# A change to a kernel

A Trainium2 kernel in raw Bass. Each change is traced through the code before it is run; then its result is given, and at the end why.

## The inputs

The reference program's inputs, by name, type and shape:

~~~text
L0_attn_x: float32 [2, 1024, 128]
L0_attn_miu_x: float32 [1, 1, 128]
L0_attn_lambda_: float32 [5, 1, 1, 128]
L0_attn_A_lora: float32 [128, 160]
L0_attn_B_lora: float32 [5, 32, 128]
L0_attn_td_miu: float32 [1, 1, 128]
L0_attn_td_A: float32 [128, 64]
L0_attn_td_B: float32 [64, 128]
L0_attn_u: float32 [2, 64]
L0_attn_Wr: float32 [128, 128]
L0_attn_Wk: float32 [128, 128]
L0_attn_Wv: float32 [128, 128]
L0_attn_Wg: float32 [128, 128]
L0_attn_Wo: float32 [128, 128]
L0_attn_gn_gamma: float32 [128]
L0_attn_gn_beta: float32 [128]
L0_ffn_router_w: float32 [128, 16]
L0_ffn_w1: float32 [16, 128, 256]
L0_ffn_b1: float32 [16, 256]
L0_ffn_w2: float32 [16, 256, 128]
L0_ffn_b2: float32 [16, 128]
L0_c: float32 [2, 128]
L0_wmod: float32 [128, 768]
L1_attn_Wq: float32 [128, 512]
L1_attn_Wk: float32 [128, 512]
L1_attn_Wv: float32 [128, 512]
L1_attn_Wo: float32 [512, 128]
L1_ffn_gate_w: float32 [8, 128]
L1_ffn_w1: float32 [8, 128, 704]
L1_ffn_w2: float32 [8, 704, 128]
L1_ffn_w3: float32 [8, 128, 704]
L1_c: float32 [2, 128]
L1_wmod: float32 [128, 768]
~~~

## The kernel

This version passes the check below. Parts that the changes do not touch are left out, as marked.

~~~python
from contextlib import ExitStack
import numpy as np
import concourse.bass as bass
from concourse import mybir
F32 = mybir.dt.float32
I32 = mybir.dt.int32
U32 = mybir.dt.uint32
ALU = mybir.AluOpType
ACT = mybir.ActivationFunctionType
AX = mybir.AxisListType
P = 128
BATCH, SEQ, C = 2, 1024, 128
CHUNKS = SEQ // P
TILES = BATCH * CHUNKS
LN_EPS = 1e-5
RW_HEADS, RW_DIM = 2, 64
LORA = 32
MIXES = 5
TD_RANK = 64
LEAF = 32
GN_EPS = 1e-5 * RW_HEADS
LEVELS = 7
# ... lines 23 to 25 left out
USED_ROWS = OVER0 + EXTRA0 * P
# ... lines 27 to 51 left out
def shape_constants():
# ... lines 53 to 77 left out
    at, cols = {}, 0
    for name, a in parts.items():
        at[name] = (cols, cols + a.shape[1])
        cols += a.shape[1]
    return at, np.concatenate([np.asarray(a, np.float32) for a in parts.values()], axis=1)
CONST_AT, _ = shape_constants()
CONST_COLS = max(b for _, b in CONST_AT.values())
def bass_adaln_stack(nc, t, out):
    ctx = ExitStack()
    with ctx:
        def sb(name, shape, dt=F32):
            return ctx.enter_context(nc.sbuf_tensor(name, shape, dt))
        def sem(name):
            return ctx.enter_context(nc.semaphore(name))
# ... lines 92 to 96 left out
        x_bc = x_sb[:, :, :].rearrange("p (b c) n -> p b c n", b=BATCH)
        eps_pow = sb("eps_pow", [P, 16])
        mod_col = sb("mod_col", [P, 2, 4, BATCH])
        mod_row = sb("mod_row", [P, 2, 2, BATCH, C])
        sbw = sb("sbw", [P, 2, 2, BATCH, C])
        quad = ctx.enter_context(nc.psum_tensor("quad", [P, 4, 512], F32))
        bank = [quad[:, i, :] for i in range(4)]
        bank.append(None)
        pair = ctx.enter_context(nc.psum_tensor("pair", [P, 1024], F32))
        bank[4] = ctx.enter_context(nc.psum_tensor("bank6", [P, 512], F32))
# ... lines 107 to 115 left out
        t["moe0_slots"] = nc.dram_tensor("moe0_slots", (SLOTS, PAY0), F32, kind="Internal").ap()
# ... lines 117 to 166 left out
def rwkv_phase(nc, t, const, x_sb, x_bc, eps_pow, mod_col, mod_row, bank, pair, cst, W0T, mv, rstd, W1, s_w1, s_w2,
               sbw_all, h_all, blank, s_fill, router, s_router, gate, s_gate1, wall, s_wall, mx, oh, idf, ends,
               slot, s_sent):
    with ExitStack() as ctx:
        def sb(name, shape, dt=F32):
            return ctx.enter_context(nc.sbuf_tensor(name, shape, dt))
        def sem(name):
            return nc.alloc_semaphore(name)
# ... lines 175 to 186 left out
        s_rows, s_clamp, s_sbw, s_set = sem("s_rows"), sem("s_clamp"), sem("s_sbw"), sem("s_set")
        s_stat, s_var, s_rstd = sem("s_stat"), sem("s_var"), sem("s_rstd")
        sbw = sbw_all[:, 0]
# ... lines 190 to 195 left out
        N = BATCH * P
        lamb, miu, td_miu, bonus, gamma, beta = (W0T[n] for n in ("lamb", "miu", "td_miu", "bonus", "gamma", "beta"))
        a_lora, b_pad, b_last, td_a, td_b, wT = (W0T[n] for n in ("a_lora", "b_pad", "b_last", "td_a", "td_b", "wT"))
        xn = sb("xn", [P, BATCH, C])
        hT = sb("hT", [P, BATCH, P + 1])
# ... lines 201 to 204 left out
        xx = sb("xx", [P, MIXES, BATCH, P])
        tw = sb("tw", [TD_RANK, N])
        ew = sb("ew", [P, N])
        rl1 = [sb(f"rl{m}", [P, N]) for m in range(1, LEVELS + 1)]
        kl1 = [sb(f"kl{m}", [P, N]) for m in range(1, LEVELS + 1)]
        tot1 = [sb(f"tot{m}", [P, N >> m]) for m in range(1, LEVELS + 1)]
# ... lines 211 to 215 left out
        vs = [sb(f"v_sb{q}", [P, BATCH, C]) for q in range(2)]
        eg = sb("eg", [P, N])
        gT = sb("gT", [P, N])
        leafs = sb("leafs", [P, 4, LEAF])
        att = sb("att", [P, 4, P])
# ... lines 221 to 228 stand in the diff
        s_zero = sem("s_zero")
        s_xn = sem("s_xn")
        s_carry, s_shift = sem("s_carry"), sem("s_shift")
        s_xt = sem("s_xt")
        s_ht = sem("s_ht")
        s_dxa = sem("s_dxa")
        s_xm = sem("s_xm")
        s_lora = sem("s_lora")
# ... lines 237 to 243 stand in the diff
        s_ew = sem("s_ew")
        s_evac = sem("s_evac")
        s_diag = sem("s_diag")
# ... lines 247 to 251 left out
        s_leaf = sem("s_leaf")
        s_att = sem("s_att")
        s_off = sem("s_off")
        s_ktT = sem("s_ktT")
        s_ktm = sem("s_ktm")
        s_kv = sem("s_kv")
        s_cross = sem("s_cross")
        s_state = sem("s_state")
        s_gn = sem("s_gn")
        s_grs = sem("s_grs")
        s_yn = sem("s_yn")
        s_zt = sem("s_zt")
        s_z = sem("s_z")
        s_zg = sem("s_zg")
        s_o = sem("s_o")
# ... lines 267 to 272 stand in the diff
        nmv = sb("nmv", [P, BATCH, 2])
        nrstd = sb("nrstd", [P, BATCH])
        hTr = sb("r_hT", [P, BATCH, P])
# ... lines 276 to 295 left out
        s_nst, s_nrstd, s_nmod = sem("s_nst"), sem("s_nrstd"), sem("s_nmod")
        block = ctx.enter_context(nc.Block())
        flat = "p b n -> p (b n)"
# ... lines 299 to 307 left out
        def _(sp):
            sp.dma_start(cT[:, :, :], t["c_cols"]).then_inc(s_c, 16)
            x_rows = t["L0_attn_x"].rearrange("b (c p) n -> p b c n", p=P)
            sp.dma_start(x_bc[:, :, 0, :], x_rows[:, :, 0, :]).then_inc(s_x0, 16)
# ... lines 312 to 315 left out
            for b in range(BATCH):
                sp.dma_start(x_bc[:, b, 1:, :], x_rows[:, b, 1:, :]).then_inc(s_x, 16)
# ... lines 318 to 328 left out
            sp.wait_ge(s_set, 3)
# ... lines 330 to 361 left out
        def _(dve):
# ... lines 363 to 374 left out
            def input_statistics(c0, c1):
                for b in range(BATCH):
                    for c in range(c0, c1):
                        dve.bn_stats(stats_bc[:, b, c, :], x_bc[:, b, c, :]).then_inc(s_stat, 1)
                dve.wait_ge(s_stat, BATCH * c1)
                for b in range(BATCH):
                    for c in range(c0, c1):
                        dve.bn_aggr(mv_bc[:, b, c, :], stats_bc[:, b, c, :]).then_inc(s_var, 1)
            def columns(layer):
                dve.wait_ge(s_cols, layer + 1)
                cols = bank[3][:, layer * 4:(layer + 1) * 4].rearrange("p (n b) -> p n b", n=2)
                for n in range(2):
                    dve.tensor_scalar(mod_col[:, layer, n, :], cols[:, n, :], float(n), None, ALU.add).then_inc(s_colv, 1)
# ... lines 388 to 406 left out
            def carry(n):
                dve.tensor_copy(hT[:, :, 0:1], hT[:, :, P:P + 1]).then_inc(s_carry, 1)
            def norm(n):
                dve.wait_ge(s_rstd, 2)
                for b in range(BATCH):
                    dve.tensor_scalar(xn[:, b, :], x_bc[:, b, bass.ds(n, 1), :],
                                      mv[:, bass.ds(n + b * CHUNKS, 1), 0:1], rstd[:, bass.ds(n + b * CHUNKS, 1)],
                                      ALU.subtract, ALU.mult).then_inc(s_xn, 1)
# ... lines 415 to 420 left out
            def mix(n):
                if n == 0:
                    dve.wait_ge(s_w0["mix"], 16 * 3)
                for f in range(MIXES):
                    if f == 0:
                        dve.wait_ge(s_mix, n + 1)
                    dve.scalar_tensor_tensor(out=xx[:, f], in0=mixed(f).rearrange("p (b n) -> p b n", b=BATCH), scalar=lamb[:, f:f + 1], in1=dxa[:, :, :],
                                             op0=ALU.add, op1=ALU.mult).then_inc(s_scaled, 1)
# ... lines 429 to 431 left out
            def front():
# ... lines 433 to 441 left out
                mix(0)
# ... lines 443 to 447 left out
                dve.wait_ge(s_const, 16)
                dve.wait_ge(s_sbw, 4)
                dve.wait_ge(s_clamp, 8)
# ... lines 451 to 456 stand in the diff
                dve.nop(nofuse=True)
                for u in range(4):
                    dve.bn_aggr(gmv[:, u, :], gst[:, u, :]).then_inc(s_gn, 1)
            def normalise(n, q):
                dve.wait_ge(s_grs, n * 2 + 2)
                for u in range(4):
                    dve.tensor_scalar(yn[:, u // 2, (u % 2) * RW_DIM:(u % 2 + 1) * RW_DIM], y[:, u, :], gmv[:, u, 0:1],
                                      grs[:, u:u + 1], ALU.subtract, ALU.mult).then_inc(s_yn, 1)
            def output(n, q):
                dve.wait_ge(s_o, n + 1)
                dve.wait_ge(s_iter, n + 1)
# ... lines 468 to 473 stand in the diff
                    dve.bn_stats(nst[:, b, :], x_bc[:, b, bass.ds(n, 1), :]).then_inc(s_nst, 1)
                dve.wait_ge(s_nst, n * 4 + 2)
                dve.nop(nofuse=True)
                for b in range(BATCH):
                    dve.bn_aggr(nmv[:, b, :], nst[:, b, :]).then_inc(s_nst, 1)
                dve.wait_ge(s_nst, n * 4 + 4)
                for b in range(BATCH):
# ... lines 481 to 487 stand in the diff
                    dve.scalar_tensor_tensor(out=hn, in0=hn, scalar=nrstd[:, b:b + 1], in1=sbw[:, 0, b:b + 1, :],
                                             op0=ALU.mult, op1=ALU.add).then_inc(s_nmod, 1)
            def span(k):
                a, b = BATCHES[k]
                return range(a * BATCH, b * BATCH), slice(a * BATCH, b * BATCH), (b - a) * BATCH
# ... lines 493 to 497 left out
            def chosen(k, tiles):
                for c in tiles:
                    if k < 2:
                        dve.wait_ge(s_rlg, c // BATCH + 1)
                    else:
                        dve.wait_ge(s_rlog, c // BATCH + 1)
                    dve.max(mx_bc[:, c % BATCH, c // BATCH, :], source(k, c)).then_inc(s_rmx, 1)
                for c in tiles:
                    dve.wait_ge(s_rmx, c + 1)
                    dve.max_index(idx[:, c, :], mx_bc[:, c % BATCH, c // BATCH, :], source(k, c)).then_inc(s_ridx, 1)
            def one_hot(k):
                tiles, at, count = span(k)
                dve.wait_ge(s_ridx, at.stop + k)
                dve.tensor_copy(idf[:, at], idx[:, at, 0]).then_inc(s_ridx, 1)
                dve.wait_ge(s_ridx, at.stop + k + 1)
                dve.tensor_tensor(oh[:, at, :], cst("iota16")[:, None, :].to_broadcast([P, count, E0]),
                                  idf[:, at, None].to_broadcast([P, count, E0]), ALU.is_equal).then_inc(s_roh, 1)
            def keep_ranks():
                dve.wait_ge(s_rank, 1)
                dve.tensor_copy(kept[:, :, :], bank[3][:, 0:WIDEST * E0].rearrange("p (c e) -> p c e", e=E0))\
                    .then_inc(s_kept, 1)
# ... lines 519 to 522 left out
            def place_of(k):
                new_tiles(k)
                new_places(k)
            def new_tiles(k):
# ... lines 527 to 529 left out
                here = slice(0, count + 1)
# ... lines 531 to 535 left out
                dve.scalar_tensor_tensor(out=new_i[:, :], in0=ranked[:, count, :], scalar=float(P), in1=full_k[:, :],
                                         op0=ALU.add, op1=ALU.subtract).then_inc(s_place, 1)
# ... lines 538 to 549 left out
            def new_places(k):
                tiles, at, count = span(k)
                ranked = ranked_of(k)
                here = slice(0, count + 1)
# ... lines 554 to 557 left out
                dve.tensor_tensor(target[:, here, :], shift[:, here, :], ranked, ALU.add).then_inc(s_place, 1)
# ... lines 559 to 572 left out
            def leaf_mask(m):
                mask = cst("leaf")[:, m * LEAF:(m + 1) * LEAF].bitcast(U32)
                return mask[:, None, :].to_broadcast([P, 4, LEAF])
            def step(i, q, prepare, tail):
                rl, kl, tot = rls[q], kls[q], tots[q]
# ... lines 578 to 585 stand in the diff
                        dve.wait_ge(s_r, i * LEVELS + m)
                        dve.wait_ge(s_rc, i * 2 * LEVELS + 2 * m)
                    tp = per(tot[m], m)
# ... lines 589 to 606 stand in the diff
                        if tail:
                            output(i - 1, 1 - q)
                if prepare:
                    mix(i + 1)
                if i == 0:
                    input_statistics(*REST)
# ... lines 613 to 633 stand in the diff
                    one_hot(0)
# ... lines 635 to 648 stand in the diff
            def place_last_but_one(n, q):
                place_of(2)
                next_of(2)
            def route_last(n, q):
                chosen(3, range(14, 16))
                one_hot(3)
                place_of(3)
            steps(dve, front, step, (statistics, last_but_one, normalise, place_last_but_one, output, moe_input,
                                     route_last))
        @block.gpsimd
        def _(pool):
            pool.sem_inc(s_iter, 1)
            def difference(n):
# ... lines 662 to 671 stand in the diff
                pool.tensor_scalar(rstd_bc[:, :, c0:c1], mv_bc[:, :, c0:c1, 1], LN_EPS, None, ALU.add).then_inc(s_rstd, 1)
                pool.wait_ge(s_rstd, count + 1)
                pool.tensor_tensor(rstd_bc[:, :, c0:c1], rstd_bc[:, :, c0:c1], eps_bc[:, :, c0:c1], ALU.pow)\
                    .then_inc(s_rstd, 1)
# ... lines 676 to 682 left out
            def front():
                pool.memset(eps_pow[:, :], -0.5).then_inc(s_set, 1)
                pool.memset(blank[:, :, :], 0.0).then_inc(s_set, 1)
                pool.wait_ge(s_set, 2)
                deviations(*FIRST)
                difference(0)
                deviations(*NEXT)
# ... lines 690 to 702 stand in the diff
                pool.tensor_tensor(zT[:, :, :], zT[:, :, :], gT[:, :].rearrange("p (b n) -> p b n", b=BATCH),
                                   ALU.mult).then_inc(s_zg, 1)
            def add(n, q):
                pool.wait_ge(s_gated, n + 1)
                pool.tensor_tensor(x_bc[:, :, bass.ds(n, 1), :], x_bc[:, :, bass.ds(n, 1), :],
                                   gated[:, :, None, :], ALU.add).then_inc(s_iter, 1)
            def moe_deviation(n, q):
# ... lines 710 to 716 stand in the diff
                a, b = BATCHES[k]
                pool.wait_ge(s_place, k * 10 + 10)
                pool.tensor_copy(slot_bc[:, :, a:b].rearrange("p b c -> p c b"), place_cb[:, a:b, :]).then_inc(s_slot, 1)
# ... lines 720 to 727 left out
            def step(i, q, prepare, tail):
                kl, tot = kls[q], tots[q]
                start(pool, i)
                for m in lv:
                    if m:
                        pool.wait_ge(s_tot, i * LEVELS + m)
                        pool.wait_ge(s_k, i * LEVELS + m)
                        pool.wait_ge(s_rc, i * 2 * LEVELS + 2 * m)
                    pool.tensor_tensor(halves(kl[m + 1], m)[:, :, 0], halves(kl[m], m)[:, :, 0],
                                       per(tot[m], m)[:, :, 1:2].to_broadcast([P, N >> (m + 1), 1 << m]),
# ... lines 738 to 755 stand in the diff
                    send(range(0, 6))
            def send_first(n, q):
                send(range(6, 8))
# ... lines 759 to 769 left out
            steps(pool, front, step, (send_first, deviation, send_second, gated_heads, send_third, add, moe_deviation,
                                      send_last))
            pool.wait_ge(s_iter, CHUNKS + 1)
        @block.scalar
        def _(act):
# ... lines 775 to 802 left out
            def lora_tanh(n):
                act.wait_ge(s_lora, n + 1)
                act.activation(lh[:, :], bank[1][:, 0:N], ACT.Tanh).then_inc(s_lh, 1)
                rows = slice(3 * LORA, 4 * LORA)
                act.activation(lh4[rows, :], bank[1][rows, N:2 * N], ACT.Tanh).then_inc(s_lh, 1)
            def decay_tanh(n):
                act.wait_ge(s_td, n * 2 + 1)
                act.activation(tw[:, :], bank[1][0:TD_RANK, 0:N], ACT.Tanh).then_inc(s_tw, 1)
# ... lines 811 to 815 left out
            def take_decay_r_g(n, q):
                if n == 0:
                    act.wait_ge(s_w0["project"], 16 * 4)
                act.wait_ge(s_td, n * 2 + 2)
# ... lines 820 to 834 left out
            def scale_heads(n, q):
                act.wait_ge(s_zt, n + 1)
                act.activation(zT[:, :, :], bank[4][:, N:2 * N].rearrange("p (b n) -> p b n", b=BATCH), ACT.Identity,
                               bias=beta[:, 0:1], scale=gamma[:, 0:1]).then_inc(s_z, 1)
            def take_logits(n):
                act.wait_ge(s_rlog, n + 1)
                act.activation(lg[:, n * BATCH:(n + 1) * BATCH, :],
                               bank[2][:, 256:256 + BATCH * E0].rearrange("p (b e) -> p b e", b=BATCH),
                               ACT.Copy).then_inc(s_rlg, 1)
            def take_h(n):
                act.wait_ge(s_rxt, n + 1)
                act.activation(hTr[:, :, :], bank[2][:, 0:N].rearrange("p (b n) -> p b n", b=BATCH),
                               ACT.Copy).then_inc(s_rht, 1)
            def step(i, q, prepare, tail):
                rl, kl = rls[q], kls[q]
                start(act, i)
                for m in lv:
                    if m:
                        act.wait_ge(s_r, i * LEVELS + m)
                        act.wait_ge(s_k, i * LEVELS + m)
                        act.wait_ge(s_rc, i * 2 * LEVELS + 2 * m)
                    act.activation(halves(rl[m + 1], m)[:, :, 0], halves(rl[m], m)[:, :, 0],
                                   ACT.Copy).then_inc(s_rc, 1)
                    act.activation(halves(kl[m + 1], m)[:, :, 1], halves(kl[m], m)[:, :, 1],
# ... lines 859 to 872 stand in the diff
                        doubled(i, q, kls, kd, 0)
                if prepare:
                    act.wait_ge(s_ktT, i + 1)
                    act.activation(ktm[:, :, :], bank[4][:, 0:N].rearrange("p (b n) -> p b n", b=BATCH),
                                   ACT.Copy).then_inc(s_ktm, 1)
# ... lines 878 to 880 left out
                act.wait_ge(s_leaf, i * 5 + 5)
                act.activation(att[0:64, :, 64:128], scores[0:64, :, 160:224], ACT.Copy).then_inc(s_off, 1)
                act.activation(att[0:32, :, 32:64], scores[0:32, :, 224:256], ACT.Copy).then_inc(s_off, 1)
                act.activation(att[64:96, :, 96:128], scores[64:96, :, 224:256], ACT.Copy).then_inc(s_off, 1)
                if prepare:
# ... lines 886 to 894 left out
        def _(pe):
# ... lines 896 to 902 left out
            def rows(layer, parts, out):
# ... lines 904 to 914 left out
            def lora(n):
                pe.wait_ge(s_xm, n + 1)
                pe.matmul(bank[1][:, 0:N], a_lora[:, 0:P], xm[:, :, :].rearrange(flat), start=True, stop=True)
                pe.matmul(bank[1][3 * LORA:4 * LORA, N:2 * N], a_lora[:, P:P + LORA], xm[:, :, :].rearrange(flat),
                          start=True, stop=True, tile_position=(0, 3 * LORA)).then_inc(s_lora, 1)
            def mix(n):
                pe.wait_ge(s_lh, n * 2 + 2)
                if not isinstance(n, int) or n:
                    pe.wait_ge(s_gate, n)
                for f in range(4):
                    rows = slice(f * LORA, (f + 1) * LORA)
                    pe.matmul(mixed(f), b_pad[rows, f, :], lh[rows, :], start=True, stop=True,
                              tile_position=(f * LORA, 0))
# ... lines 928 to 950 stand in the diff
                pe.wait_ge(s_ident, 16)
                columns(0)
                keep_busy(2)
                transpose_x(0)
                rows(0, (2, 5), pair[:, 0:512])
                rows(0, (3, 4), bank[4])
# ... lines 957 to 959 left out
                pe.wait_ge(s_w0["mix"], 16 * 3)
                pe.wait_ge(s_colv, 4)
                mix(0)
# ... lines 963 to 968 stand in the diff
            def leaf_scores(slot, k_op, r_op):
                for u in range(4):
                    h, b = u // 2, u % 2
                    rows = slice(h * RW_DIM, (h + 1) * RW_DIM)
                    for k in range(4):
                        cols = slice(b * P + k * LEAF, b * P + (k + 1) * LEAF)
                        pe.matmul(pair[k * LEAF:(k + 1) * LEAF, u * 256 + slot * LEAF:u * 256 + (slot + 1) * LEAF],
                                  k_op[rows, cols], r_op[rows, cols], start=True, stop=True,
                                  tile_position=(h * RW_DIM, k * LEAF))
            def transpose_heads(n, q):
                pe.wait_ge(s_yn, n * 4 + 4)
                for b in range(BATCH):
                    last = pe.transpose(bank[4][:, N + b * P:N + (b + 1) * P], yn[:, b, :], cst("ident"))
                last.then_inc(s_zt, 1)
# ... lines 983 to 990 left out
            def transpose_h(n):
                pe.wait_ge(s_nmod, n * 4 + 4)
                for b in range(BATCH):
                    last = pe.transpose(bank[2][:, b * P:(b + 1) * P], h_bc[:, b, n, :], cst("ident"))
                last.then_inc(s_rxt, 1)
            def logits(n):
                pe.wait_ge(s_router, 16)
                pe.wait_ge(s_rht, n + 1)
                for b in range(BATCH):
                    last = pe.matmul(bank[2][:, 256 + b * E0:256 + (b + 1) * E0], hTr[:, b, :], router[:, :], start=True,
                                     stop=True)
                last.then_inc(s_rlog, 1)
# ... lines 1003 to 1005 left out
            def first_rows(k):
                out, first, count, wide = blocks(k)
                if k == 0:
                    pe.wait_ge(s_const, 16)
                    rows = cst("first16")
                else:
                    pe.wait_ge(s_place, k * 10 - 2)
                    rows = target[:, blocks(k - 1)[2], :]
                pe.matmul(out[:, 0:wide * E0], cst("ident"), rows[:, None, :].to_broadcast([P, wide, E0]), start=True,
                          stop=False, skip_group_check=True)
            def ranks(k):
                out, first, count, wide = blocks(k)
                pe.wait_ge(s_roh, k + 1)
                pe.matmul(out[:, 0:count * E0], cst("before"), oh[:, first:first + count, :].rearrange("p c e -> p (c e)"),
                          start=False, stop=True, skip_group_check=True)
                for n in range(count):
                    last = pe.matmul(out[:, (n + 1) * E0:wide * E0], cst("ones"),
                                     oh[:, first + n:first + n + 1, :].to_broadcast([P, wide - 1 - n, E0]), start=False,
                                     stop=True, skip_group_check=True)
                last.then_inc(s_rank, 1)
            def step(i, q, prepare, tail):
                rl, kl, v_sb = rls[q], kls[q], vs[q]
                keep_busy(5 if tail else 2)
# ... lines 1029 to 1036 stand in the diff
                    pe.wait_ge(s_r, i * LEVELS + m)
                    pe.wait_ge(s_k, i * LEVELS + m)
# ... lines 1039 to 1057 stand in the diff
                if i == CHUNKS - 2:
                    pe.wait_ge(s_kept, 1)
                if prepare:
                    mix(i + 1)
                pe.wait_ge(s_diag, i * 4 + 4)
                pe.nop(nofuse=True)
                leaf_scores(0, kd, rd)
                pe.wait_ge(s_r, i * LEVELS + 6)
                pe.wait_ge(s_k, i * LEVELS + 6)
                pe.wait_ge(s_rc, i * 2 * LEVELS + 12)
                pe.nop(nofuse=True)
                for b in range(BATCH):
                    for k in (0, 2):
                        s0 = b * P + k * LEAF
                        for h in range(RW_HEADS):
                            rows, at = slice(h * RW_DIM, (h + 1) * RW_DIM), (h * BATCH + b) * 256
                            pe.matmul(pair[k * LEAF:(k + 1) * LEAF, at + 224:at + 256],
                                      kl[5][rows, s0:s0 + LEAF], rl[5][rows, s0 + LEAF:s0 + 2 * LEAF], start=True,
                                      stop=True, tile_position=(h * RW_DIM, k * LEAF))
                for b in range(BATCH):
                    for h in range(RW_HEADS):
                        rows, at = slice(h * RW_DIM, (h + 1) * RW_DIM), (h * BATCH + b) * 256
                        last = pe.matmul(pair[0:64, at + 160:at + 224], kl[6][rows, b * P:b * P + 64],
                                         rl[6][rows, b * P + 64:b * P + 128], start=True, stop=True,
                                         tile_position=(h * RW_DIM, 0))
                last.then_inc(s_leafmm, 1)
                pe.wait_ge(s_k, i * LEVELS + 7)
                pe.wait_ge(s_r, i * LEVELS + 7)
                pe.wait_ge(s_rc, i * 2 * LEVELS + 14)
                if tail:
                    pe.wait_ge(s_gated, i)
                if prepare:
# ... lines 1090 to 1122 stand in the diff
                first_rows(2)
                logits(n - 1)
                keep_busy(2, 3)
                ranks(2)
# ... lines 1127 to 1133 left out
                logits(n)
# ... lines 1135 to 1141 left out
def expert_phase(nc, t, const, bank, cst, wall, s_wall, h_all, ends, s_sent, mx, gate,
                 gate_rows, s_gate, yt, weight, slot, s_back):
    with ExitStack() as ctx:
        def sb(name, shape, dt=F32):
            return ctx.enter_context(nc.sbuf_tensor(name, shape, dt))
        def sem(name):
            return nc.alloc_semaphore(name)
# ... lines 1149 to 1176 left out
        def _(sp):
            rows = t["moe0_slots"][0:USED_ROWS, :].rearrange("(e p) n -> p e n", p=P)
# ... lines 1179 to 1182 left out
            def store(a, b):
                sp.wait_ge(e_y, b)
                sp.dma_start(rows[:, a:b, :], yg[:, a:b, :]).then_inc(s_out, 16)
            sp.wait_ge(s_sent, 16 * TILES)
            for g, (a, b) in enumerate(LOADS):
                sp.dma_start(xg[:, a:b, :], rows[:, a:b, :]).then_inc(s_x[g], 16)
            for g, (a, b) in enumerate(OVER):
                sp.dma_start(xg[:, E0 + a:E0 + b, :], rows[:, E0 + a:E0 + b, :]).then_inc(s_x[len(LOADS) + g], 16)
# ... lines 1191 to 1283 left out
def layer1_phase(nc, t, const, x_sb, x_bc, eps_pow, sbw, mod_col, mod_row, quad, bank, pair, cst, hT_all, W, s_w1, s_w2,
                 s_fill, gate_rows, yt, weight, slot0, s_back, wall, h_all, out):
    with ExitStack() as ctx:
        def sb(name, shape, dt=F32):
            return ctx.enter_context(nc.sbuf_tensor(name, shape, dt))
        def sem(name):
            return nc.alloc_semaphore(name)
# ... lines 1291 to 1293 left out
        D = HL_DIM
        H = range(HPG)
        J = range(GROUPS)
        hT = [sb(f"h_hT{b}", [P, P]) for b in range(BATCH)]
# ... lines 1298 to 1316 left out
        nst = sb("g_st", [P, BATCH, 6])
# ... lines 1318 to 1330 left out
        place_of = sb("g_place_of", [P, BATCH * 2])
# ... lines 1332 to 1350 left out
        here = sb("g_here", [1, TABLE1])
# ... lines 1352 to 1379 left out
        NT, NB = ALL1, 3
# ... lines 1381 to 1407 left out
        def live(i, k, d, last=UNITS):
# ... lines 1409 to 1456 left out
        def _(pe):
# ... lines 1458 to 1473 left out
            def project(i, k):
# ... lines 1475 to 1477 left out
                cols = slice(j * P, (j + 1) * P)
# ... lines 1479 to 1531 left out
            def from_states(i, k):
# ... lines 1533 to 1542 left out
                for part in range(2):
                    if live(i, k, 0):
                        for h in H:
                            pe.matmul(left[head(h), part * P:(part + 1) * P],
                                      states[k][head(h), (0 if part else 2 * D):(D if part else 3 * D)],
                                      qk[k][head(h), 1 - part, :], start=(part == 0), stop=False,
                                      tile_position=(h * D, h * D), skip_group_check=True)
# ... lines 1550 to 1562 left out
            def from_chunk(i, k):
# ... lines 1564 to 1573 left out
                if live(i, k, -2):
# ... lines 1575 to 1578 left out
                    for h in H:
                        last = pe.matmul(right[head(beside(h)), 0:P], kg[q][:, 1, head(h)], old[:, h, 0:P],
                                         start=False, stop=True, tile_position=(0, beside(h) * D),
                                         skip_group_check=True)
                if live(i, k, -2, LAST):
# ... lines 1584 to 1587 left out
                    for h in H:
                        last = pe.matmul(right[head(h), P + 2 * D:P + 3 * D], kqt[q][:, 1, head(h)],
                                         vt[q][:, head(h)], start=False, stop=True, tile_position=(0, h * D),
                                         skip_group_check=True)
# ... lines 1592 to 1621 left out
            def turn(n):
# ... lines 1623 to 1627 left out
                for k in range(halves(n)):
                    rows = xg[n % NB][:, k, 0:C] if n < TILES1 else pays[(CHUNKS - 1) % 2][:, k, 0, 0:C]
# ... lines 1630 to 1646 left out
            def down(n):
# ... lines 1648 to 1651 left out
                for k in range(halves(n)):
                    if n:
                        pe.wait_ge(f_y, before(n - 1) + min(k + 1, halves(n - 1)))
                    cols = slice(k * P, (k + 1) * P)
# ... lines 1656 to 1755 left out
        def _(dve):
# ... lines 1757 to 1796 left out
            def normalise(m):
                dve.wait_ge(r_st, m * 4 + 4)
                for b in range(BATCH):
                    dve.scalar_tensor_tensor(out=hn[:, b, None, :], in0=x_bc[:, b, bass.ds(m, 1), :],
                                             scalar=nmv[:, b, 0:1], in1=sbw[:, 1, b:b + 1, :], op0=ALU.subtract,
                                             op1=ALU.mult).then_inc(r_mod, 1)
                dve.wait_ge(r_mod, m * 2 + 2)
                dve.wait_ge(r_rstd, m * 2 + 2)
                if m >= 2:
                    dve.wait_ge(r_sent[m % 2], m // 2 * 64)
                for b in range(BATCH):
                    dve.scalar_tensor_tensor(out=pays[m % 2][:, b, 0, 0:C], in0=hn[:, b, :], scalar=nrstd[:, b:b + 1],
                                             in1=sbw[:, 0, b, :], op0=ALU.mult, op1=ALU.add).then_inc(r_h, 1)
            def logits(m):
                dve.wait_ge(r_gl, m * 2 + 2)
                for b in range(BATCH):
                    dve.tensor_reduce(lg[:, b, 0:E], gprod[:, b, :, :], AX.X, ALU.add).then_inc(r_lg, 1)
# ... lines 1814 to 2057 left out
        def _(pool):
# ... lines 2059 to 2075 left out
            def deviation(m):
                pool.wait_ge(r_st, m * 4 + 4)
                pool.nop(nofuse=True)
                pool.tensor_scalar(nrstd[:, :], nmv[:, :, 1], LN_EPS, None, ALU.add).then_inc(r_rstd, 1)
                pool.wait_ge(r_rstd, m * 2 + 1)
                pool.tensor_tensor(nrstd[:, :], nrstd[:, :], eps_pow[:, 0:BATCH], ALU.pow).then_inc(r_rstd, 1)
# ... lines 2082 to 2298 left out
~~~

## The check

Each version is built for the chip and then run in the instruction-level simulator with its race detector on. The run must end, and the outputs must be finite and agree with the reference within bounds. A version can fail by a data race, a semaphore race, a deadlock, NaN or inf, wrong values, a read of memory that it has not written, or a refusal by the build. The simulator fills memory that was never written with NaN and refuses most reads of bytes that still belong to an earlier tile. The race detector takes semaphore waits and drains, with what follows from them, as order. Queue order serves between TensorE's matmuls and transposes, except in the row-tile case below; on another engine it does not order a compute instruction's write after an earlier compute instruction's read, whatever the distance. It also counts as data races, when nothing orders them, two engines on one PSUM bank and 32-partition quadrant, reads included; two matmuls from different row tiles of one tiling mode into one bank and quadrant; and two Pool instructions in which different Q7 cores both read or both write the same 16 partitions, the cores being counted from each operand's start partition. A wait on an engine's compute instruction covers its earlier compute instructions. Most reads of SBUF or PSUM bytes last written under another tensor's name are refused, padding included.

## Change 1, to the kernel above

~~~diff
--- before.py
+++ after.py
@@ -221,8 +221,9 @@
         ktm = sb("ktm", [P, BATCH, P])
         state = sb("state", [P, BATCH, P])
         gst = sb("gst", [P, 4, 6])
-        gmv = sb("gmv", [P, 4, 2])
-        grs = sb("grs", [P, 4])
+        gmv = sb("gmv", [P, 4 + BATCH, 2])
+        grs = sb("grs", [P, 4 + BATCH])
+        eps_both = sb("eps_both", [P, 4 + BATCH])
         yn = sb("yn", [P, BATCH, C])
         zT = sb("zT", [P, BATCH, P])
         gated = sb("gated", [P, BATCH, C])
@@ -237,7 +238,6 @@
         s_lh = sem("s_lh")
         s_mix = sem("s_mix")
         s_scaled = sem("s_scaled")
-        s_xx = sem("s_xx")
         s_proj = sem("s_proj")
         s_td = sem("s_td")
         s_tw = sem("s_tw")
@@ -267,6 +267,7 @@
         s_gate = sem("s_gate")
         s_gated = sem("s_gated")
         s_gT = sem("s_gT")
+        s_y, s_att_low = sem("s_y"), sem("s_att_low")
         s_iter = sem("s_iter")
         h_bc = h_all.rearrange("p (b c) n -> p b c n", b=BATCH)
         nst = sb("nst", [P, BATCH, 6])
@@ -451,6 +452,7 @@
                 dve.memset(bank[5][:, N:2 * N], 0.0).then_inc(s_cross, 1)
             y = bank[5][:, 0:N].rearrange("p (u n) -> p u n", u=4)
             def statistics(n, q):
+                dve.wait_ge(s_y, n + 1)
                 for u in range(4):
                     dve.bn_stats(gst[:, u, :], y[:, u, :]).then_inc(s_gn, 1)
                 dve.wait_ge(s_gn, n * 8 + 4)
@@ -468,6 +470,25 @@
                 dve.scalar_tensor_tensor(out=gated[:, :, :], in0=bank[4][:, 0:N].rearrange("p (b n) -> p b n", b=BATCH),
                                          scalar=0.5, in1=mod_row[:, 0, 0], op0=ALU.mult, op1=ALU.mult)\
                     .then_inc(s_gated, 1)
+            def moe_centred(n):
+                dve.wait_ge(s_iter, n + 2)
+                for b in range(BATCH):
+                    dve.bn_stats(nst[:, b, :], x_bc[:, b, n, :]).then_inc(s_nst, 1)
+                dve.wait_ge(s_nst, n * 4 + 2)
+                dve.nop(nofuse=True)
+                for b in range(BATCH):
+                    dve.bn_aggr(gmv[:, 4 + b, :], nst[:, b, :]).then_inc(s_nst, 1)
+                dve.wait_ge(s_nst, n * 4 + 4)
+                for b in range(BATCH):
+                    dve.scalar_tensor_tensor(out=h_bc[:, b, n, :], in0=x_bc[:, b, n, :], scalar=gmv[:, 4 + b, 0:1],
+                                             in1=sbw[:, 1, b, :], op0=ALU.subtract, op1=ALU.mult).then_inc(s_nmod, 1)
+            def moe_scaled(n):
+                dve.wait_ge(s_grs, n * 2 + 4)
+                dve.wait_ge(s_nmod, n * 4 + 2)
+                for b in range(BATCH):
+                    dve.scalar_tensor_tensor(out=h_bc[:, b, n, :], in0=h_bc[:, b, n, :],
+                                             scalar=grs[:, 4 + b:5 + b], in1=sbw[:, 0, b, :], op0=ALU.mult,
+                                             op1=ALU.add).then_inc(s_nmod, 1)
             def moe_input(n, q):
                 dve.wait_ge(s_iter, n + 2)
                 for b in range(BATCH):
@@ -481,7 +502,7 @@
                     dve.scalar_tensor_tensor(out=h_bc[:, b, bass.ds(n, 1), :], in0=x_bc[:, b, bass.ds(n, 1), :],
                                              scalar=nmv[:, b, 0:1], in1=sbw[:, 1, b:b + 1, :], op0=ALU.subtract,
                                              op1=ALU.mult).then_inc(s_nmod, 1)
-                dve.wait_ge(s_nrstd, n * 2 + 2)
+                dve.wait_ge(s_nrstd, (n - CHUNKS + 2) * 2 + 2)
                 dve.wait_ge(s_nmod, n * 4 + 2)
                 for b in range(BATCH):
                     hn = h_bc[:, b, bass.ds(n, 1), :]
@@ -578,8 +599,6 @@
                 start(dve, i)
                 if prepare:
                     carry(i + 1)
-                if tail:
-                    statistics(i - 1, 1 - q)
                 for m in lv:
                     if m:
                         dve.wait_ge(s_tot, i * LEVELS + m)
@@ -589,18 +608,21 @@
                     dve.tensor_tensor(tot[m + 1][:, :], tp[:, :, 0], tp[:, :, 1], ALU.mult).then_inc(s_tot, 1)
                     dve.tensor_tensor(halves(rl[m + 1], m)[:, :, 1], halves(rl[m], m)[:, :, 1],
                                       tp[:, :, 0:1].to_broadcast([P, N >> (m + 1), 1 << m]), ALU.mult).then_inc(s_r, 1)
-                    if i == CHUNKS - 1 and m == 0:
-                        chosen(1, range(8, 10))
+                    if i >= 2 and m == 0:
+                        moe_centred(i - 2)
                     if tail and m == 0:
-                        normalise(i - 1, 1 - q)
+                        statistics(i - 1, 1 - q)
                     if prepare and m == 1:
                         lora_input(i + 1)
-                    if i == CHUNKS - 1 and m == 5:
-                        chosen(1, range(10, 12))
-                        one_hot(1)
-                    if m == 4:
-                        if i == CHUNKS - 2:
-                            keep_ranks()
+                    if i >= 2 and m == 2:
+                        moe_scaled(i - 2)
+                    if tail and m == 2:
+                        normalise(i - 1, 1 - q)
+                    if i == CHUNKS - 2 and m == 4:
+                        keep_ranks()
+                    if i == CHUNKS - 1 and m == 4:
+                        chosen(1, range(8, 10))
+                    if m == 5:
                         if tail:
                             dve.wait_ge(s_zg, i)
                         gate(i)
@@ -613,21 +635,26 @@
                 if i == CHUNKS - 1:
                     new_places(0)
                     next_of(0)
+                    chosen(1, range(10, 12))
+                    one_hot(1)
                 scores = pair[:, :].rearrange("p (u n) -> p u n", u=4)
                 dve.wait_ge(s_leafmm, i + 1)
+                dve.wait_ge(s_att_low, i * 2)
                 for m in range(5):
                     if m:
                         dve.wait_ge(s_leaf, i * 5 + m)
                     dve.copy_predicated(leafs[:, :, :], leaf_mask(m), scores[:, :, m * LEAF:(m + 1) * LEAF])\
                         .then_inc(s_leaf, 1)
+                if prepare:
+                    dve.wait_ge(s_kv, i + 1)
+                    for b in range(BATCH):
+                        dve.scalar_tensor_tensor(out=state[:, b, :], in0=state[:, b, :], scalar=tot[LEVELS][:, b:b + 1],
+                                                 in1=bank[5][:, N + b * P:N + (b + 1) * P], op0=ALU.mult,
+                                                 op1=ALU.add).then_inc(s_state, 1)
                 dve.wait_ge(s_leaf, i * 5 + 5)
-                for k in range(4):
+                for k in range(2):
                     rows = slice(k * LEAF, (k + 1) * LEAF)
                     dve.tensor_copy(att[rows, :, rows], leafs[rows, :, :]).then_inc(s_att, 1)
-                if i == CHUNKS - 1:
-                    place_of(1)
-                if tail:
-                    moe_input(i - 1, 1 - q)
                 if 2 <= i < 2 + BATCHES[0][1]:
                     chosen(0, range((i - 2) * BATCH, (i - 1) * BATCH))
                 if i == CHUNKS - 3:
@@ -635,14 +662,9 @@
                 if i == CHUNKS - 2:
                     new_tiles(0)
                 if i == CHUNKS - 1:
+                    place_of(1)
+                    moe_input(i - 1, 1 - q)
                     next_of(1)
-                dve.wait_ge(s_kv, i + 1)
-                if not prepare:
-                    return
-                for b in range(BATCH):
-                    dve.scalar_tensor_tensor(out=state[:, b, :], in0=state[:, b, :], scalar=tot[LEVELS][:, b:b + 1],
-                                             in1=bank[5][:, N + b * P:N + (b + 1) * P], op0=ALU.mult,
-                                             op1=ALU.add).then_inc(s_state, 1)
             def last_but_one(n, q):
                 chosen(2, range(12, 14))
                 one_hot(2)
@@ -662,10 +684,6 @@
                 pool.wait_ge(s_ht, n * 2 + 2)
                 pool.wait_ge(s_carry, n + 1)
                 pool.tensor_tensor(dxa[:, :, :], hT[:, :, 0:P], hT[:, :, 1:], ALU.subtract).then_inc(s_dxa, 1)
-            def mix(n):
-                for f in range(MIXES):
-                    pool.wait_ge(s_scaled, n * MIXES + (f + 1))
-                    pool.tensor_tensor(xx[:, f], xx[:, f], hT[:, :, 1:], ALU.add).then_inc(s_xx, 1)
             def deviations(c0, c1):
                 pool.wait_ge(s_var, BATCH * c1)
                 count = 2 * ((FIRST, NEXT, REST).index((c0, c1)))
@@ -690,13 +708,28 @@
                 shifts(*NEXT)
                 pool.wait_ge(s_const, 16)
                 pool.tensor_copy(blank[:, :, C], cst("spare1")).then_inc(s_set, 1)
-                mix(0)
+                pool.memset(eps_both[:, 0:4], GN_EPS).then_inc(s_set, 1)
+                pool.memset(eps_both[:, 4:], LN_EPS).then_inc(s_set, 1)
+                pool.wait_ge(s_set, 5)
+            def both_deviations(i):
+                here = slice(0, 4 + BATCH if i >= 2 else 4)
+                pool.wait_ge(s_gn, i * 8)
+                if i >= 2:
+                    pool.wait_ge(s_nst, i * 4 - 4)
+                pool.tensor_tensor(grs[:, here], gmv[:, here, 1], eps_both[:, here], ALU.add).then_inc(s_grs, 1)
+                pool.wait_ge(s_grs, i * 2 - 1)
+                pool.tensor_tensor(grs[:, here], grs[:, here], eps_pow[:, here], ALU.pow).then_inc(s_grs, 1)
+            def low_blocks(i):
+                pool.wait_ge(s_leaf, i * 5 + 5)
+                for k in range(2, 4):
+                    rows = slice(k * LEAF, (k + 1) * LEAF)
+                    pool.tensor_copy(att[rows, :, rows], leafs[rows, :, :]).then_inc(s_att_low, 1)
             def deviation(n, q):
                 pool.wait_ge(s_gn, n * 8 + 8)
                 pool.nop(nofuse=True)
-                pool.tensor_scalar(grs[:, :], gmv[:, :, 1], GN_EPS, None, ALU.add).then_inc(s_grs, 1)
+                pool.tensor_scalar(grs[:, 0:4], gmv[:, 0:4, 1], GN_EPS, None, ALU.add).then_inc(s_grs, 1)
                 pool.wait_ge(s_grs, n * 2 + 1)
-                pool.tensor_tensor(grs[:, :], grs[:, :], eps_pow[:, 0:4], ALU.pow).then_inc(s_grs, 1)
+                pool.tensor_tensor(grs[:, 0:4], grs[:, 0:4], eps_pow[:, 0:4], ALU.pow).then_inc(s_grs, 1)
             def gated_heads(n, q):
                 pool.wait_ge(s_z, n + 1)
                 pool.wait_ge(s_gate, n + 1)
@@ -710,7 +743,7 @@
                 pool.wait_ge(s_nst, n * 4 + 4)
                 pool.nop(nofuse=True)
                 pool.tensor_scalar(nrstd[:, :], nmv[:, :, 1], LN_EPS, None, ALU.add).then_inc(s_nrstd, 1)
-                pool.wait_ge(s_nrstd, n * 2 + 1)
+                pool.wait_ge(s_nrstd, (n - CHUNKS + 2) * 2 + 1)
                 pool.tensor_tensor(nrstd[:, :], nrstd[:, :], eps_pow[:, 0:BATCH], ALU.pow).then_inc(s_nrstd, 1)
             place_cb = slotf[:, :].rearrange("p (c b) -> p c b", b=BATCH)
             def slots_of(k):
@@ -738,18 +771,17 @@
                                        ALU.mult).then_inc(s_k, 1)
                     if prepare and m == 1:
                         difference(i + 1)
-                    if tail and m == 0:
-                        deviation(i - 1, 1 - q)
-                    if tail and m == 2:
+                    if tail and m == 1:
+                        both_deviations(i)
+                    if tail and m == 3:
                         gated_heads(i - 1, 1 - q)
                 if tail:
                     add(i - 1, 1 - q)
-                if prepare:
-                    mix(i + 1)
                 if i == 0:
                     deviations(*REST)
                     shifts(*REST)
-                if tail:
+                low_blocks(i)
+                if i == CHUNKS - 1:
                     moe_deviation(i - 1, 1 - q)
                 if i == CHUNKS - 1:
                     slots_of(0)
@@ -859,14 +891,14 @@
                                    ACT.Copy).then_inc(s_rc, 1)
                     if prepare and m == 0:
                         modulate(i + 1)
-                    if i >= 2 and m == 0:
-                        take_h(i - 2)
-                    if tail and m == 1:
-                        scale_heads(i - 1, 1 - q)
-                    if i >= 2 and m == 2:
-                        take_logits(i - 2)
                     if prepare and m == 3:
                         lora_tanh(i + 1)
+                    if i >= 2 and m == 3:
+                        take_h(i - 2)
+                    if tail and m == 3:
+                        scale_heads(i - 1, 1 - q)
+                    if i >= 2 and m == 5:
+                        take_logits(i - 2)
                     if m == 4:
                         doubled(i, q, rls, rd, 1)
                     if m == 5:
@@ -928,23 +960,30 @@
                 rows = slice(3 * LORA, 4 * LORA)
                 pe.matmul(mixed(4), b_last[rows, :], lh4[rows, :], start=True, stop=True,
                           tile_position=(3 * LORA, 0)).then_inc(s_mix, 1)
+            def decay_input(n):
+                pe.wait_ge(s_scaled, n * MIXES + 1)
+                pe.matmul(bank[1][0:TD_RANK, 0:N], td_a[:, :], hT[:, :, 1:], start=True, stop=False)
+                pe.matmul(bank[1][0:TD_RANK, 0:N], td_a[:, :], xx[:, 0].rearrange(flat), start=False,
+                          stop=True).then_inc(s_td, 1)
             def project(n):
-                pe.wait_ge(s_xx, n * MIXES + 1)
-                pe.matmul(bank[1][0:TD_RANK, 0:N], td_a[:, :], xx[:, 0].rearrange(flat), start=True,
-                          stop=True).then_inc(s_td, 1)
-                pe.wait_ge(s_xx, n * MIXES + 3)
-                pe.matmul(bank[2][:, 0:N], wT[:, 0, :], xx[:, 1].rearrange(flat), start=True, stop=True)
-                for b in range(BATCH):
-                    last = pe.matmul(bank[2][:, N + b * P:N + (b + 1) * P], xx[:, 2, b, :], wT[:, 1, :], start=True,
-                                     stop=True)
+                pe.wait_ge(s_scaled, n * MIXES + 2)
+                pe.matmul(bank[2][:, 0:N], wT[:, 0, :], hT[:, :, 1:], start=True, stop=False)
+                pe.matmul(bank[2][:, 0:N], wT[:, 0, :], xx[:, 1].rearrange(flat), start=False, stop=True)
+                pe.wait_ge(s_scaled, n * MIXES + 3)
+                for b in range(BATCH):
+                    cols = bank[2][:, N + b * P:N + (b + 1) * P]
+                    pe.matmul(cols, hT[:, b, 1:], wT[:, 1, :], start=True, stop=False)
+                    last = pe.matmul(cols, xx[:, 2, b, :], wT[:, 1, :], start=False, stop=True)
                 last.then_inc(s_proj, 1)
                 pe.wait_ge(s_tw, n + 1)
                 pe.matmul(bank[1][:, N:2 * N], td_b[:, :], tw[:, :], start=True, stop=True).then_inc(s_td, 1)
-                pe.wait_ge(s_xx, n * MIXES + 4)
-                pe.matmul(bank[3][:, 0:N], wT[:, 2, :], xx[:, 3].rearrange(flat), start=True,
+                pe.wait_ge(s_scaled, n * MIXES + 4)
+                pe.matmul(bank[3][:, 0:N], wT[:, 2, :], hT[:, :, 1:], start=True, stop=False)
+                pe.matmul(bank[3][:, 0:N], wT[:, 2, :], xx[:, 3].rearrange(flat), start=False,
                           stop=True).then_inc(s_proj, 1)
-                pe.wait_ge(s_xx, n * MIXES + 5)
-                pe.matmul(bank[0][:, N:2 * N], wT[:, 3, :], xx[:, 4].rearrange(flat), start=True,
+                pe.wait_ge(s_scaled, n * MIXES + 5)
+                pe.matmul(bank[0][:, N:2 * N], wT[:, 3, :], hT[:, :, 1:], start=True, stop=False)
+                pe.matmul(bank[0][:, N:2 * N], wT[:, 3, :], xx[:, 4].rearrange(flat), start=False,
                           stop=True).then_inc(s_proj, 1)
             def front():
                 pe.wait_ge(s_silu, 3)
@@ -963,6 +1002,7 @@
                 rows(1, (2, 5), pair[:, 512:1024])
                 rows(1, (3, 4), bank[5])
                 pe.wait_ge(s_w0["project"], 16 * 4)
+                decay_input(0)
                 project(0)
                 pe.wait_ge(s_clamp, 8)
                 pe.wait_ge(s_sbw, 4)
@@ -1029,8 +1069,6 @@
                 start(pe, i)
                 if prepare:
                     transpose_x(i + 1)
-                if i >= 2:
-                    transpose_h(i - 2)
                 if tail:
                     keep_busy(2)
                 for m in (1, 2, 3, 4):
@@ -1039,19 +1077,22 @@
                     pe.wait_ge(s_rc, i * 2 * LEVELS + 2 * m)
                     pe.nop(nofuse=True)
                     leaf_scores(m, kl[m], rl[m])
-                    if i >= 2 and m == 1:
-                        logits(i - 2)
                     if tail and m == 1:
                         keep_busy(2)
-                        transpose_heads(i - 1, 1 - q)
                     if prepare and m == 2:
                         lora(i + 1)
                     elif m == 2:
                         keep_busy(3, 3)
+                    if i >= 2 and m == 3:
+                        transpose_h(i - 2)
+                    if tail and m == 3:
+                        transpose_heads(i - 1, 1 - q)
+                    if i >= 2 and m == 4:
+                        logits(i - 2)
                     if i == CHUNKS - 2 and m == 2:
                         first_rows(0)
                         ranks(0)
-                    if tail and m == 3:
+                    if tail and m == 4:
                         output(i - 1, 1 - q)
                 if i >= 2:
                     pe.wait_ge(s_rlg, i - 1)
@@ -1090,33 +1131,37 @@
                     for b in range(BATCH):
                         last = pe.transpose(bank[4][:, b * P:(b + 1) * P], kl[7][:, b * P:(b + 1) * P], cst("ident"))
                     last.then_inc(s_ktT, 1)
+                for b in range(BATCH):
+                    pe.matmul(bank[5][:, b * P:(b + 1) * P], rl[7][:, b * P:(b + 1) * P], state[:, b, :],
+                              start=(b == 0), stop=False, skip_group_check=True)
+                if prepare:
+                    decay_input(i + 1)
+                    pe.wait_ge(s_ktm, i + 1)
+                    if i == 0:
+                        pe.wait_ge(s_cross, 1)
+                    for b in range(BATCH):
+                        for h in range(RW_HEADS):
+                            cols = slice(h * RW_DIM, (h + 1) * RW_DIM)
+                            last = pe.matmul(bank[5][cols, N + b * P + h * RW_DIM:N + b * P + (h + 1) * RW_DIM],
+                                             ktm[:, b, cols], v_sb[:, b, cols], start=False, stop=True,
+                                             tile_position=(0, h * RW_DIM), skip_group_check=True)
+                    last.then_inc(s_kv, 1)
                     project(i + 1)
                 else:
                     first_rows(1)
                     ranks(1)
                     keep_busy(2, 3)
-                pe.wait_ge(s_att, i * 4 + 4)
+                pe.wait_ge(s_att, i * 2 + 2)
+                pe.wait_ge(s_att_low, i * 2 + 2)
                 pe.wait_ge(s_off, i * 3 + 3)
-                for b in range(BATCH):
-                    pe.matmul(bank[5][:, b * P:(b + 1) * P], rl[7][:, b * P:(b + 1) * P], state[:, b, :],
-                              start=True, stop=False, skip_group_check=True)
+                if prepare:
+                    pe.wait_ge(s_state, i * 2 + 2)
+                for b in range(BATCH):
                     for h in range(RW_HEADS):
                         last = pe.matmul(bank[5][:, b * P + h * RW_DIM:b * P + (h + 1) * RW_DIM],
                                          att[:, h * BATCH + b, :], v_sb[:, b, h * RW_DIM:(h + 1) * RW_DIM], start=False,
                                          stop=True, skip_group_check=True)
-                if not prepare:
-                    last.then_inc(s_kv, 1)
-                    return
-                pe.wait_ge(s_ktm, i + 1)
-                if i == 0:
-                    pe.wait_ge(s_cross, 1)
-                for b in range(BATCH):
-                    for h in range(RW_HEADS):
-                        cols = slice(h * RW_DIM, (h + 1) * RW_DIM)
-                        last = pe.matmul(bank[5][cols, N + b * P + h * RW_DIM:N + b * P + (h + 1) * RW_DIM],
-                                         ktm[:, b, cols], v_sb[:, b, cols], start=True, stop=True,
-                                         tile_position=(0, h * RW_DIM), skip_group_check=True)
-                last.then_inc(s_kv, 1)
+                last.then_inc(s_y, 1)
             def drain(n, q):
                 transpose_h(n - 1)
                 keep_busy(3, 3)
~~~

### Trace

1. Hunks in order.
- `gmv` and `grs` grow to 6 columns; `eps_both` is new; `s_xx` goes; `s_y` and `s_att_low` are new.
- DVE: `statistics` waits on `s_y`. `moe_centred` and `moe_scaled` are new (`nst`, `gmv[4:]`, `grs[4:]`, `h_bc`, `s_nst`, `s_nmod`). The `s_nrstd` count is rebased.
- DVE step: calls move between levels, `s_att_low` is waited on, the `state` update moves up, and `att` copies cover k = 0, 1.
- Pool: `mix` goes; `both_deviations` and `low_blocks` (`att`, `leafs`, partitions 64:128) are new.
- ACT: `take_h`, `scale_heads` and `take_logits` move later.
- PE: `decay_input` is new; it and `project` accumulate `hT` and `xx` products in banks 0 to 3; the transposes move; bank 5 is reordered with new `start` flags.

2. Do the counts meet?
- `s_grs`: `both_deviations(i)` gives 2i−1 and 2i. At i=1 `normalise(0)` waits 2. At i=2 `moe_scaled(0)` waits 4. At i=7 the count is 14, and the tail `deviation(7)` waits 15 and gives 16.
- `s_nst`: `moe_centred(0)` reaches 4, and `both_deviations(2)` waits `i * 4 - 4` = 4. At i=7 it waits 24, which `moe_centred(5)` gives; `moe_input(6)` goes on to 28.
- `s_nrstd`: n=6 waits 1 on Pool and 2 on DVE; n=7 waits 3 and 4. These two are the only calls left.
- `s_iter`: `moe_centred(i-2)` waits i, which `add(i-2)` gives in step i−1.
- `s_att` and `s_att_low` each rise by 2 a step, and `s_state` by 2 a step up to step 6, matching `i * 2 + 2`. Step 7 neither increments nor waits on `s_kv`.
All of these agree.

3. Is `eps_both` written before it is read? Two memsets take `s_set` to 4 and 5, and `pool.wait_ge(s_set, 5)` follows. `eps_pow` has 16 columns and 6 are read. `gmv[:, 4:]` is read only for i ≥ 2, after `moe_centred`. Does `sp.wait_ge(s_set, 3)` still mean the `blank` copy? All increments come from Pool, and the copy is still the third.

4. Is there a cycle in the level loop?
- DVE m=2 waits for Pool m=1, which needs `statistics` from DVE m=0.
- Pool m=3 `gated_heads` waits `s_z` from ACT m=3, which waits `s_zt` from PE m=3. PE m=3 needs `s_k` 3, `s_r` 3, `s_rc` 6 and `s_yn` from DVE m=2, all of which come earlier.
- PE m=4 needs `s_k` 4 and `s_rc` 8, both issued before the blocking calls of level 3.
- PE `s_rlg` i−1 comes from ACT m=5, which needs `s_rlog` from PE m=4.
- At i=7, `chosen(1, range(8, 10))` waits `s_rlg` 5 (step 6), and `range(10, 12)` waits 6 (ACT m=5 of step 7).
- DVE `s_kv` needs PE `decay_input`, whose `s_scaled` DVE gave earlier in `mix`.
No loop appears among the printed waits.

5. Do the bank 5 flags give the right sums? The Trainium skill, "PSUM — Partial Sum Buffer", states that a first matmul clears the written bits over the whole bank on the quadrants it writes, and that later matmuls overwrite where the bit is clear. The b=0 matmul writes 128 partitions with `start=True`. The b=1 matmul (columns 128:256) and the `ktm` blocks (columns 256:512) therefore overwrite. The `att` matmuls add on columns 0:256. The off-diagonal blocks keep the zeros of the memset.

6. Is bank 5 shared between engines without order?
- The first matmul of step i follows `pe.wait_ge(s_gated, i)`, which covers `normalise(i-1)`.
- At i=0 the `s_r` waits cover the DVE memset.
- The `state` update follows `s_kv`, which also covers PE's read of `state`.
- The `att` matmuls follow `s_state`, and `statistics` follows `s_y`.
Each pair has its wait.

7. `hT` is now read by PE. `lora` waited on `s_xm` earlier, and `s_scaled` follows the read of `dxa`, which `difference` wrote after `s_ht`. The next write to columns 1: is `modulate`, whose waits are left out. The removed Pool `mix` also ordered `dxa`; `difference(i+2)` still waits `s_carry`, given by DVE after its `mix(i+1)`.

8. The first write to `bank[2]` now follows `s_scaled` n·5+2, where the old wait implied n·5+3. It collides with DVE only if `mixed(2)` lies in bank 2. The definition of `mixed` is left out, so this stays open.

9. `low_blocks` by address. DVE's `dve.wait_ge(s_att_low, i * 2)` protects `leafs`. The Pool write to `att` follows `s_leaf`, then `s_leafmm`, then PE's read of step i−1. ACT writes `att[64:96, :, 96:128]` and Pool writes `att[64:96, :, 64:96]`, which are disjoint.

10. `low_blocks` by Q7 core. For k=2 the operands start at partition 64, so counted from the start partition core 0 has 64–79 and core 1 has 80–95. For k=3, cores 0 and 1 have 96–127. The two copies do not overlap each other. The neighbouring Pool instructions span 128 partitions, where core 4 reads and writes 64–79 and core 6 has 96–111. The check counts different cores both reading or both writing the same 16 partitions as a race. The Trainium skill, "GPSIMD Engine Reference", warns that consecutive Pool instructions are no barrier between the cores. Does a wait order each neighbour?

11. Step 1 by hand. Pool issues `add(0)`, which increments `s_iter` to 2, and then `low_blocks(1)`, whose only wait is `s_leaf` 10.
- DVE gives `s_leaf` 10. Its last wait on `s_iter` is `dve.wait_ge(s_iter, n + 1)` = 1 in `output(0)`. The wait for 2 comes in `moe_centred(0)`, in step 2.
- `s_att_low` 2 covers only Pool's step 0, and `s_zg` 1 covers Pool up to level 3.
- `s_leafmm` 2 follows `s_k` 13, the Pool multiply of level 5, which precedes `add(0)`.
So neither `add(0)` nor the level-6 multiply is known complete. Core 4 of `add(0)` and core 0 of the copy both read and both write partitions 64–79 with nothing between them. Steps 2 to 7 repeat the pattern, since no wait depends on timing here.

12. Step 0. The neighbours are `deviations(*REST)` and `shifts(*REST)` before, and the level-0 multiply of step 1 after. The bodies of `shifts` and `start` are left out, so the same conflict may show one step earlier.

13. Weighing. Counts, flags and first writes close, and no deadlock was found. The bank 2 question of step 8 is possible only, and would also be a data race. The core conflict of step 11 follows from printed lines on every schedule, provided the rule holds for partitions whatever the tensor, as its wording says. The forecast is a data race between the `low_blocks` copies and an adjoining 128-partition Pool instruction, by step 1 at the latest.

Verdict before the run: it fails with a data race (chance of passing: 20 in 100).

### Result

The version failed with a data race.

~~~text
RaceCondition: Serialization hazard (Pool instruction with Q7 core 4 reading SBUF partitions 64-79 then Pool instruction with Q7 core 0 reading SBUF partitions 64-79): the earlier instruction is Pool instruction #29 and engine Pool is only synchronized with Pool instructions through #28 when the current instruction issues; two Q7 cores both reading, or both writing, the same 16 SBUF partitions at the same time can corrupt data and hang the Pool engine (seen on trn2 hardware). Make the Pool engine wait for the earlier instruction's completion before it issues the current one.
Earlier instruction:
I-1168 :  PL TensorTensor wait:S[s_rstd]>=6 out=[dt.float32@minus_mean_rstd_set+4:[[16, 128], [8, 2], [1, 4]]] in=[dt.float32@minus_mean_rstd_set+4:[[16, 128], [8, 2], [1, 4]], dt.float32@rstd0_set+4:[[16, 128], [8, 2], [1, 4]]] op=AluOpType.mult  update:S[s_shift]++1
Current instruction:
I-1170 :  PL TensorCopy wait:S[s_leaf]>=5 out=[dt.float32@att_set+32832:[[512, 32], [128, 4], [1, 32]]] in=[dt.float32@leafs_set+8192:[[128, 32], [1, 128]]]  update:S[s_att_low]++1
~~~

## Trying a fix

Step 12 anticipated this: instruction #29, the `s_shift` multiply likely from `shifts(*REST)`, has core 4 on partitions 64-79, where core 0 runs the k=2 copy (`s_att_low`). Step 11 gives the later cases. Waits must precede and follow both copies; moving step 0's deviations avoids `s_shift`'s unprinted count.

~~~diff
--- before.py
+++ after.py
@@ -721,8 +721,11 @@
                 pool.tensor_tensor(grs[:, here], grs[:, here], eps_pow[:, here], ALU.pow).then_inc(s_grs, 1)
             def low_blocks(i):
+                pool.wait_ge(s_iter, i + 1)
+                pool.wait_ge(s_k, i * LEVELS + 7)
                 pool.wait_ge(s_leaf, i * 5 + 5)
                 for k in range(2, 4):
                     rows = slice(k * LEAF, (k + 1) * LEAF)
                     pool.tensor_copy(att[rows, :, rows], leafs[rows, :, :]).then_inc(s_att_low, 1)
+                pool.wait_ge(s_att_low, i * 2 + 2)
             def deviation(n, q):
                 pool.wait_ge(s_gn, n * 8 + 8)
@@ -778,8 +781,8 @@
                 if tail:
                     add(i - 1, 1 - q)
+                low_blocks(i)
                 if i == 0:
                     deviations(*REST)
                     shifts(*REST)
-                low_blocks(i)
                 if i == CHUNKS - 1:
                     moe_deviation(i - 1, 1 - q)
~~~

In step 0 `s_k` 7 covers the last Pool multiply; later `s_iter` i + 1 covers `add(i - 1)`. `s_att_low` 2i + 2 holds the next Pool work behind both copies. `deviations(*REST)` now follows `s_leaf` 5, which needs only earlier tiles, so a cycle is unlikely. The main risk is a hidden second race, above all the bank 2 question of step 8, since `mixed` is not printed. Chance of passing: 72 in 100.

The patched version passed the check.

The run confirms that the waits around both copies, together with the move of `low_blocks(i)`, clear the check; it does not test each part alone, and the patched version was not run on a chip. The patch cures the fault. It gives up overlap of the copies with neighbouring Pool work, and in step 0 `deviations(*REST)` and `shifts(*REST)` now run behind the leaf work. That `shifts(*REST)` issued the multiply was a guess at a left-out body. The try's statement that `s_leaf` 5 needs only earlier tiles was not exact: in step 0 DVE issues `input_statistics(*REST)` before the leaf copies, but the printed body of `input_statistics` does not wait on Pool's `deviations(*REST)`.

## Why change 1 failed

The deciding rule comes from the check's statement: two Q7 cores may not both read, or both write, the same 16 partitions unordered, with cores counted from each operand's start partition, whatever the tensors. Before the change, `for k in range(4)` kept all four copies on DVE. The message says the overlap can corrupt data and hang the Pool engine, as seen on trn2.

The trace in hindsight. Steps 10 and 11 decided it. The pair that step 11 worked out, `add(0)` in step 1, is not the reported one and was not reached. Step 12 rested on the left-out bodies of `shifts` and `start`; the message settles that the conflict shows in step 0. Step 7 rested on the left-out waits of `modulate`, step 8 on the left-out `mixed`; the patched version keeps `decay_input`, `project` and the bank 5 flags unchanged and passes, so the check raises neither doubt.

To carry over. For any two Pool compute instructions, count the Q7 cores of each operand from its start partition. Where different cores both read, or both write, the same 16 partitions, check that a wait or an explicit drain covers the completion of the earlier instruction before the later one issues, even where the tensors differ.
